# A change to a kernel

A Trainium2 kernel in Tile. Each change is traced through the code before it is run; then its result is given, and at the end why.

## The inputs

From the reference program:

~~~python
kernel_name = 'mk_flamingo_gated_d1_seqx_r2_6b4097'
~~~

The reference program's inputs, by name, type and shape:

~~~text
x: float32 [16, 224, 512]
ctx_768: float32 [16, 750, 384]
mask_BxS2_bk0: bool [16, 750]
g_xattn: float32 [1]
g_ffn: float32 [1]
L0_xattn_W_q: float32 [512, 512]
L0_xattn_W_k: float32 [384, 512]
L0_xattn_W_v: float32 [384, 512]
L0_xattn_W_o: float32 [512, 512]
L0_xattn_b_o: float32 [512]
L0_ffn_w1: float32 [2048, 512]
L0_ffn_b1: float32 [2048]
L0_ffn_w2: float32 [512, 2048]
L0_ffn_b2: float32 [512]
~~~

## The kernel

This version passes the check below. Parts that the changes do not touch are left out, as marked.

~~~python
from contextlib import ExitStack
import concourse.bass as bass
import concourse.tile as tile
from concourse import mybir
from concourse.masks import make_identity
from concourse._compat import with_exitstack
F32 = mybir.dt.float32
BF16 = mybir.dt.bfloat16
AF = mybir.ActivationFunctionType
ALU = mybir.AluOpType
AX = mybir.AxisListType
HEADS = 8
DH = 64
EPS = 1e-5
FMAX = 3.4028234663852886e38
RND = 12582912.0
GROUP = 4
CAPS = (192,) * 8 + (128,) * 8
F8 = mybir.dt.float8e4
def order_batches(ctx, tc, sh, mask, x, context):
    nc = tc.nc
    P = 128
    B, J = mask.shape
    S = x.shape[1]
    NJ = 6
    TJ = J // NJ
    const = sh.const
    sel = ctx.enter_context(tc.tile_pool(name="sel", bufs=1))
    ps = ctx.enter_context(tc.tile_pool(name="ps_sel", bufs=1, space=bass.MemoryType.PSUM))
    m8 = sel.tile([B, J], mask.dtype, name="m8")
    nc.sync.dma_start(m8, mask)
    m = sel.tile([B, J], BF16, name="m")
    def numbers(tile, pattern, base, step):
        nc.gpsimd.iota(
            tile, pattern=pattern, base=base, channel_multiplier=step, allow_small_or_imprecise_dtypes=True
        )
    number = sel.tile([B, 1], F32, name="number")
    numbers(number, [[0, 1]], 0, 1)
    across = sel.tile([B, B], F32, name="across")
    numbers(across, [[1, B]], 0, 0)
    number_of = sel.tile([B, P], F32, name="number_of")
    numbers(number_of, [[0, P]], 0, 1)
    spread_no = sel.tile([P, 4, 8], F32, name="spread_no")
    start = sel.tile([P, B], F32, name="start")
    numbers(start, [[-S, B]], 0, 0)
    at = sel.tile([P, 4, 8], F32, name="at_token")
    numbers(at, [[7 * P, 4], [P, 8]], 0, 1)
    def spread(dst, src, first, second):
        by4 = src.rearrange("p (g s) -> p g s", s=4)
        first.tensor_copy(
            dst.rearrange("p g (s two) -> p g s two", two=2), by4.unsqueeze(3).to_broadcast([P, 4, 4, 2])
        )
        first.tensor_copy(dst[96:128, :, 1:2], by4[96:128, :, 1:2])
        first.tensor_copy(dst[64:128, :, 3:4], by4[64:128, :, 2:3])
        second.tensor_copy(dst[32:64, :, 5:6], by4[32:64, :, 3:4])
        second.tensor_copy(dst[64:128, :, 5:6], by4[64:128, :, 3:4])
    sh.place = const.tile([P, 192], BF16, name="place")
    sh.place_f = const.tile([P, 320], BF16, name="place_f")
    spread(spread_no, start, nc.gpsimd, nc.gpsimd)
    nc.gpsimd.tensor_tensor(at, at, spread_no, ALU.add)
    tri = sel.tile([TJ, TJ], BF16, name="tri")
    nc.gpsimd.memset(tri, 1.0)
# ... lines 63 to 65 left out
    sh.one = one = const.tile([TJ, TJ], BF16, name="one")
    nc.gpsimd.memset(one, 1.0)
    cap = sel.tile([1, B], F32, name="cap")
    nc.gpsimd.memset(cap[:, :8], CAPS[0] + 0.5)
    nc.gpsimd.memset(cap[:, 8:], CAPS[8] + 0.5)
    kept = sel.tile([B, 1], F32, name="kept_of")
# ... lines 72 to 76 left out
    key = sel.tile([B, 1], F32, name="key")
    nc.vector.scalar_tensor_tensor(key, kept, float(B), number, ALU.mult, ALU.add)
    diag = sel.tile([B, B], F32, name="diag")
    nc.vector.tensor_scalar(diag, sh.ident[:B, :B], key, None, ALU.mult)
    pk = ps.tile([B, B], F32, name="pk")
    nc.tensor.matmul(pk, lhsT=sh.ones[:B, :B], rhs=diag, start=True, stop=True)
    above = sel.tile([B, B], F32, name="above")
    nc.vector.tensor_scalar(above, pk, key, None, ALU.is_gt)
    rank = sel.tile([B, 1], F32, name="rank")
    nc.vector.tensor_reduce(rank, above, AX.X, ALU.add)
    perm = sel.tile([B, B], F32, name="perm")
    nc.vector.tensor_scalar(perm, across, rank, None, ALU.is_equal)
    kept_bc = sel.tile([B, P], F32, name="kept_bc")
    nc.vector.tensor_scalar(kept_bc, sh.ones[:B, :], kept, None, ALU.mult)
    perm16 = sel.tile([B, B], BF16, name="perm16")
    nc.gpsimd.tensor_copy(perm16, perm)
    po = ps.tile([P, 2, B], F32, name="po")
    nc.tensor.matmul(po[:, 0, :], lhsT=kept_bc, rhs=perm, start=True, stop=True)
    nc.tensor.matmul(po[:, 1, :], lhsT=number_of, rhs=perm, start=True, stop=True)
    pm = ps.tile([P, NJ, B], F32, name="pm")
    for n in range(NJ):
        nc.tensor.matmul(pm[:TJ, n, :], lhsT=m[:, n * TJ : (n + 1) * TJ], rhs=perm16, start=True, stop=True)
    mT = sel.tile([TJ, NJ, B], BF16, name="mT")
    nc.scalar.copy(mT, pm[:TJ])
    pc = ps.tile([P, NJ, B], F32, name="pc")
# ... lines 102 to 104 left out
    sh.upto = const.tile([TJ, NJ, B], F32, name="upto")
    nc.scalar.copy(sh.upto, pc[:TJ])
    sh.slots = const.tile([P, 2, B], F32, name="slots")
    nc.vector.tensor_copy(sh.slots, po)
    odd = sel.tile([1, 2, B], F32, name="odd")
    nc.vector.tensor_tensor(odd[:, 0, :], sh.slots[0:1, 0, :], cap, ALU.is_gt)
    nc.vector.tensor_scalar(odd[:, 1, :], sh.slots[0:1, 0, :], 0.5, None, ALU.is_lt)
    odds = sel.tile([1, 1], F32, name="odds")
    nc.vector.tensor_reduce(odds, odd, AX.XY, ALU.add)
    n_odd = const.tile([1, 1], mybir.dt.int32, name="n_odd")
    nc.vector.tensor_copy(n_odd, odds)
    sh.first = const.tile([P, B], F32, name="first")
    nc.scalar.activation(sh.first, sh.slots[:, 1, :], AF.Copy, scale=float(J))
    where = sel.tile([P, 4, 8], F32, name="where")
    spread(where, sh.slots[:, 1, :], nc.vector, nc.gpsimd)
    sh.token = const.tile([P, 4, 8], mybir.dt.int32, name="token")
    nc.vector.scalar_tensor_tensor(
        sh.token.rearrange("p g t -> p (g t)"),
        where.rearrange("p g t -> p (g t)"),
        float(S),
        at.rearrange("p g t -> p (g t)"),
        ALU.mult,
        ALU.add,
# ... lines 128 to 150 left out
):
    nc = tc.nc
    P = 128
    D = x.shape[2]
    C = context.shape[2]
    FF = w1.shape[0]
    ND, NC, NF = D // P, C // P, FF // P
    sh = Shared()
    sh.FF, sh.D = FF, D
    sh.const = const = ctx.enter_context(tc.tile_pool(name="const", bufs=1))
    sh.w1_dram, sh.w2_dram = w1, w2
    sh.ident = const.tile([P, P], F32, name="ident")
    sh.ident16 = const.tile([P, P], BF16, name="ident16")
    sh.ones = const.tile([P, P], F32, name="ones")
    sh.mhalf = const.tile([P, 2], F32, name="mhalf")
    sh.wk = const.tile([P, NC, D], F32, name="wk_sb")
    sh.wv = const.tile([P, NC, D], F32, name="wv_sb")
    sh.wq = const.tile([P, ND, D], F32, name="wq_sb")
    sh.wo = const.tile([P, ND, D], F32, name="wo_sb")
    sh.w1T = const.tile([P, ND, FF], F8, name="w1T")
    sh.w2T = const.tile([P, NF, D], F8, name="w2T")
    sh.bo = const.tile([P, D], F32, name="bo_bc")
    sh.b1 = const.tile([P, FF], F32, name="b1_bc")
    sh.b2 = const.tile([P, D], F32, name="b2_bc")
    sh.tgates = const.tile([P, 2], F32, name="tgates")
    gates = const.tile([P, 2], F32, name="gates")
    nc.gpsimd.memset(sh.ones, 1.0)
    make_identity(nc, sh.ident)
    with ExitStack() as stage:
        order_batches(stage, tc, sh, mask, x, context)
    nc.vector.tensor_copy(sh.ident16, sh.ident)
    nc.gpsimd.memset(sh.mhalf, -0.5)
    nc.sync.dma_start(sh.wq, w_q.rearrange("(c p) i -> p c i", p=P))
    nc.sync.dma_start(sh.wk, w_k.rearrange("(c p) i -> p c i", p=P))
    nc.sync.dma_start(sh.wv, w_v.rearrange("(c p) i -> p c i", p=P))
    nc.sync.dma_start(gates[:, 0:1], g_xattn.partition_broadcast(P))
    nc.sync.dma_start(gates[:, 1:2], g_ffn.partition_broadcast(P))
    nc.scalar.activation(sh.tgates, gates, AF.Tanh)
    def late_loads(crossed):
        nc.sync.dma_start(sh.bo, b_o.partition_broadcast(P))
        nc.sync.dma_start(sh.b2, b2.partition_broadcast(P))
        by = w_o.rearrange("(c p) i -> p c i", p=P)
        if crossed:
            h = P // 2
            nc.sync.dma_start(sh.wo[:, 0:2, :], by[:, 0:2, :])
            nc.sync.dma_start(sh.wo[:h, 2:4, :], by[h:, 2:4, :])
            nc.sync.dma_start(sh.wo[h:, 2:4, :], by[:h, 2:4, :])
        else:
            nc.sync.dma_start(sh.wo, by)
        nc.sync.dma_start(sh.b1, b1.partition_broadcast(P))
    with tc.If(sh.n_odd == 0) as few:
        with ExitStack() as stage:
# ... lines 203 to 207 left out
def ternary_weights(tc, sh, gen, evict):
    nc = tc.nc
    P = 128
    FF, D = sh.FF, sh.D
    w1, w2, w1T, w2T, ones, ident16, const = sh.w1_dram, sh.w2_dram, sh.w1T, sh.w2T, sh.ones, sh.ident16, sh.const
    inv_sw = []
    with tc.tile_pool(name="prep", bufs=2) as prep:
        NPC = 4
        W = FF * D // P // NPC
        for wi, wsrc in enumerate((w1, w2)):
            raws = []
            sums = const.tile([P, NPC], F32, name=f"wsums_{wi}")
            for k in range(NPC):
                raw = prep.tile([P, W], F32, tag="raw", name=f"raw_{wi}_{k}", bufs=6)
                rows = wsrc.shape[0] // NPC
                nc.sync.dma_start(
                    raw.rearrange("p (a d) -> p a d", d=wsrc.shape[1]),
                    wsrc[k * rows : (k + 1) * rows, :].rearrange("(a p) d -> p a d", p=P),
                )
                nc.vector.tensor_reduce(
                    sums[:, k : k + 1], raw, AX.X, ALU.add, apply_absolute_value=True
                )
                raws.append(raw)
            tot = const.tile([P, 1], F32, name=f"wtot_{wi}")
            nc.vector.tensor_reduce(tot, sums, AX.X, ALU.add)
            pt = gen([P, 1], F32, f"wtotp_{wi}")
            nc.tensor.matmul(pt, lhsT=ones, rhs=tot, start=True, stop=True)
            mean = const.tile([P, 1], F32, name=f"wmean_{wi}")
            nc.vector.tensor_scalar(mean, pt, 1.0 / (FF * D), 1e-5, ALU.mult, ALU.max)
            sw = const.tile([P, 1], F32, name=f"sw_{wi}")
            nc.vector.reciprocal(sw, mean)
            isw = const.tile([P, 1], F32, name=f"isw_{wi}")
            nc.vector.reciprocal(isw, sw)
            inv_sw.append(isw)
            for k in range(NPC):
                raw = raws[k]
                nc.vector.tensor_scalar(raw, raw, sw, -1.0, ALU.mult, ALU.max)
                nc.vector.tensor_scalar(raw, raw, 1.0, RND, ALU.min, ALU.add)
                wq16 = prep.tile([P, W], BF16, tag="wq16", name=f"wq16_{wi}_{k}")
                nc.scalar.activation(wq16, raw, AF.Copy, bias=-RND)
                if wi == 0:
                    for half in range(2):
                        pt = gen([P, 2, 4, P], BF16, f"w1p_{k}_{half}")
                        for dd in range(2):
                            for a in range(4):
                                at = a * D + (2 * half + dd) * P
                                nc.tensor.transpose(pt[:, dd, a, :], wq16[:, at : at + P], ident16)
                        evict(
                            w1T[:, 2 * half : 2 * half + 2, k * 4 * P : (k + 1) * 4 * P],
                            pt.rearrange("p d a f -> p d (a f)"),
                        )
                else:
                    for half in range(2):
                        pt = gen([P, 8, P], BF16, f"w2p_{k}_{half}")
                        for f in range(8):
                            at = (8 * half + f) * P
                            nc.tensor.transpose(pt[:, f, :], wq16[:, at : at + P], ident16)
                        evict(w2T[:, 8 * half : 8 * half + 8, k * P : (k + 1) * P], pt)
    return inv_sw
def dense_path(ctx, tc, sh, x, context, mask, out):
    nc = tc.nc
    P = 128
    B, S, D = x.shape
    _, J, C = context.shape
    FF = sh.FF
    NQ = 2
    TQ = S // NQ
    NJ = 6
    TJ = J // NJ
    JH = J // 2
    ND = D // P
    NC = C // P
    NF = FF // P
    NP = HEADS // 2
    NB = 512
    ident, ident16, mhalf = sh.ident, sh.ident16, sh.mhalf
    wk_sb, wv_sb, wq_sb, wo_sb, w1T, w2T = sh.wk, sh.wv, sh.wq, sh.wo, sh.w1T, sh.w2T
    bo_bc, b1_bc, b2_bc, tgates = sh.bo, sh.b1, sh.b2, sh.tgates
    bo_bc, b1_bc, b2_bc, tgates = bo_bc[:TQ], b1_bc[:TQ], b2_bc[:TQ], tgates[:TQ]
    pa = ctx.enter_context(tc.tile_pool(name="pa", bufs=1))
    ps_sim = ctx.enter_context(tc.tile_pool(name="ps_sim", bufs=2, space=bass.MemoryType.PSUM))
    ps_gen = ctx.enter_context(tc.tile_pool(name="ps_gen", bufs=3, space=bass.MemoryType.PSUM))
    ps_av = ctx.enter_context(tc.tile_pool(name="ps_av", bufs=1, space=bass.MemoryType.PSUM))
    turn = [0]
    def evict(dst, src):
        turn[0] += 1
        kind = {"saturate": False} if dst.dtype == F8 else {}
        if turn[0] % 2:
            nc.vector.tensor_copy(dst, src, **kind)
        else:
            nc.scalar.copy(dst, src, **kind)
    def gen(shape, dtype, name):
        return ps_gen.tile(shape, dtype, tag="gen", name=name)
    def load_context(b):
        ctx_sb = pa.tile([TJ, NJ, C], F32, tag="ctx", name=f"ctx_{b}")
        nc.sync.dma_start(ctx_sb, context[b].rearrange("(n p) c -> p n c", p=TJ))
        return ctx_sb
    ctx0 = load_context(0)
    live = {}
    def steps_context(b, ctx_sb=None):
        st = live.setdefault(b, {})
        def load():
            st["ctx"] = ctx_sb if ctx_sb is not None else load_context(b)
            st["ctxT"] = pa.tile([P, NC, J], F32, tag="ctxT", name=f"ctxT_{b}")
            st["kT"] = pa.tile([P, NP, J], F32, tag="kv", name=f"kT_{b}", bufs=3)
        def trans(c, h):
            pt = gen([P, JH], F32, f"ctxp_{b}_{c}_{h}")
            for n in range(3):
                nc.tensor.transpose(
                    pt[:, n * TJ : (n + 1) * TJ],
                    st["ctx"][:, 3 * h + n, c * P : (c + 1) * P],
                    ident[:TJ, :TJ],
                )
            evict(st["ctxT"][:, c, h * JH : (h + 1) * JH], pt)
        def keys(p, h):
            pk = gen([P, JH], F32, f"kp_{b}_{p}_{h}")
            for c in range(NC):
                nc.tensor.matmul(
                    pk,
                    lhsT=wk_sb[:, c, p * P : (p + 1) * P],
                    rhs=st["ctxT"][:, c, h * JH : (h + 1) * JH],
                    start=(c == 0),
                    stop=(c == NC - 1),
                )
            evict(st["kT"][:, p, h * JH : (h + 1) * JH], pk)
        steps = [load]
        steps += [lambda c=c, h=h: trans(c, h) for h in range(2) for c in range(NC)]
        steps += [lambda p=p, h=h: keys(p, h) for p in range(NP) for h in range(2)]
        return steps
    def values(b):
        st = live[b]
        v_sb = pa.tile([TJ, NJ, D], F32, tag="kv", name=f"v_{b}", bufs=3)
        for n in range(NJ):
            pv = gen([TJ, D], F32, f"vp_{b}_{n}")
            for c in range(NC):
# ... lines 343 to 348 left out
                )
            evict(v_sb[:, n, :], pv)
        st["v"] = v_sb
    for step in steps_context(0, ctx0):
        step()
    values(0)
    inv_sw = ternary_weights(tc, sh, gen, evict)
    pb = ctx.enter_context(tc.tile_pool(name="pb", bufs=1))
    def small(name, n=1):
        return pb.tile([TQ, n], F32, tag=f"s{n}", name=name, bufs=24 if n == 1 else 4)
    def rsqrt_into(dst, src, scale):
        nc.gpsimd.tensor_scalar(dst, src, scale, EPS, ALU.mult, ALU.add)
        nc.gpsimd.tensor_tensor(dst, dst, mhalf[:TQ, 0:1], ALU.pow)
    def layernorm(dst, src, name):
        stats = small(f"bs_{name}", 6)
        nc.vector.bn_stats(stats, src)
        mv = small(f"mv_{name}", 2)
        nc.vector.bn_aggr(mv, stats)
        rstd = small(f"rs_{name}")
        rsqrt_into(rstd, mv[:, 1:2], 1.0)
        nc.vector.tensor_scalar(dst, src, mv[:, 0:1], rstd, ALU.subtract, ALU.mult)
    def row(name):
        return pb.tile([TQ, D], F32, tag="row", name=name, bufs=4)
    def steps_query(b):
        st = live.setdefault(b, {})
        def load():
            st["y"] = []
            for q in range(NQ):
                y = pb.tile([TQ, D], F32, tag="y", name=f"y_{b}_{q}", bufs=2 * GROUP + 2)
                nc.sync.dma_start(y, x[b, q * TQ : (q + 1) * TQ, :])
                st["y"].append(y)
            mb = pb.tile([TQ, J], F32, tag="mask", name=f"mask_{b}", bufs=2)
            nc.gpsimd.dma_start(mb, mask[b].partition_broadcast(TQ))
            nc.gpsimd.tensor_scalar(mb, mb, -1.0, FMAX, ALU.add, ALU.mult)
            st["mask"] = mb
            st["qT"] = pb.tile([P, NP, S], F32, tag="qT", name=f"qT_{b}", bufs=2)
            st["xn"] = []
        def norm(q):
            xn = row(f"xn_{b}_{q}")
            layernorm(xn, st["y"][q], f"x_{b}_{q}")
            st["xn"].append(xn)
        def trans(q):
            if q == 0:
                st["xnT"] = pb.tile([P, ND, S], F32, tag="xnT", name=f"xnT_{b}", bufs=1)
            pt = gen([P, ND, TQ], F32, f"xnp_{b}_{q}")
            for d in range(ND):
                nc.tensor.transpose(
                    pt[:, d, :], st["xn"][q][:, d * P : (d + 1) * P], ident[:TQ, :TQ]
                )
            evict(st["xnT"][:, :, q * TQ : (q + 1) * TQ], pt)
        def query(p):
            pq = gen([P, S], F32, f"qp_{b}_{p}")
            for d in range(ND):
                nc.tensor.matmul(
                    pq,
                    lhsT=wq_sb[:, d, p * P : (p + 1) * P],
                    rhs=st["xnT"][:, d, :],
                    start=(d == 0),
                    stop=(d == ND - 1),
                )
            nc.scalar.mul(st["qT"][:, p, :], pq, DH**-0.5)
        steps = [load]
        steps += [lambda q=q: norm(q) for q in range(NQ)]
        steps += [lambda q=q: trans(q) for q in range(NQ)]
        steps += [lambda p=p: query(p) for p in range(NP)]
        return steps
    def scores(b, q, p):
        st = live[b]
        sims = [
            ps_sim.tile([TQ, 2, NB], F32, tag="sim", name=f"sim_{b}_{q}_{p}_{j}") for j in range(2)
# ... lines 419 to 428 left out
        if p == 0:
            st["sum", q] = pb.tile([TQ, HEADS], F32, tag="sum", name=f"sum_{b}_{q}", bufs=3)
        probs = []
        for j in range(2):
            pr = pb.tile([TQ, J], F32, tag="p", name=f"p_{b}_{q}_{p}_{j}", bufs=4)
# ... lines 434 to 450 left out
    def weighted(b, q, p, probs):
        st = live[b]
        pT = []
        for g in range(3):
# ... lines 455 to 460 left out
            t = pb.tile([TJ, 4, TQ], F32, tag="pT", name=f"pT_{b}_{q}_{p}_{g}", bufs=4)
            evict(t, pt)
            pT.append(t)
        if p == 0:
            st["av", q] = ps_av.tile([TQ, D], F32, tag="av", name=f"av_{b}_{q}")
# ... lines 466 to 476 left out
        if p == NP - 1:
            rec = pb.tile([TQ, HEADS], F32, tag="sum", name=f"rec_{b}_{q}", bufs=3)
# ... lines 479 to 487 left out
    def project(b, q):
        st = live[b]
        pt = gen([P, ND, TQ], F32, f"xop_{b}_{q}")
# ... lines 491 to 494 left out
        xoT = pb.tile([P, ND, TQ], F32, tag="pT", name=f"xoT_{b}_{q}", bufs=4)
        evict(xoT, pt)
        po = gen([TQ, D], F32, f"op_{b}_{q}")
        for d in range(ND):
# ... lines 499 to 520 left out
    def ffn_norm(b, q):
        nm = f"{b}_{q}"
        f = {}
        xn = row(f"fx_{nm}")
        layernorm(xn, live[b]["y"][q], f"f_{nm}")
        xq = pb.tile([TQ, D], BF16, tag="xq", name=f"xq_{nm}", bufs=2)
        r, sa, f["c1"] = quant_scales(xn, small(f"ss1_{nm}"), xq, D, inv_sw[0], f"1_{nm}")
        nc.vector.tensor_scalar(xn, xn, r, sa, ALU.mult, ALU.mult)
        nc.vector.tensor_scalar(xq, xn, RND, -RND, ALU.add, ALU.add)
        f["xq"] = xq
        return f
    def ffn_up(b, q, f):
        nm = f"{b}_{q}"
        pt = gen([P, ND, TQ], BF16, f"xqp_{nm}")
        for d in range(ND):
            nc.tensor.transpose(pt[:, d, :], f["xq"][:, d * P : (d + 1) * P], ident16[:TQ, :TQ])
        xqT = pb.tile([P, ND, TQ], BF16, tag="xqT", name=f"xqT_{nm}", bufs=2)
        evict(xqT, pt)
        h = pa.tile([TQ, FF], F32, tag="kv", name=f"h_{nm}", bufs=3)
        for g in range(FF // (2 * NB)):
            ph = ps_sim.tile([TQ, 2, NB], F32, tag="sim", name=f"hp_{nm}_{g}")
            for i in range(2):
                at = (2 * g + i) * NB
                for d in range(ND):
                    nc.tensor.matmul(
                        ph[:, i, :],
                        lhsT=xqT[:, d, :],
                        rhs=w1T[:, d, at : at + NB],
                        start=(d == 0),
                        stop=(d == ND - 1),
# ... lines 551 to 556 left out
        hq = pb.tile([TQ, FF], BF16, tag="hq", name=f"hq_{nm}", bufs=2)
# ... lines 558 to 562 left out
    def ffn_down(b, q, f):
        nm = f"{b}_{q}"
        hqT = pb.tile([P, NF, TQ], BF16, tag="hqT", name=f"hqT_{nm}", bufs=1)
        for g in range(NF // 8):
            pt = gen([P, 8, TQ], BF16, f"hqp_{nm}_{g}")
            for i in range(8):
                at = (8 * g + i) * P
                nc.tensor.transpose(pt[:, i, :], f["hq"][:, at : at + P], ident16[:TQ, :TQ])
            evict(hqT[:, 8 * g : 8 * g + 8, :], pt)
        po = gen([TQ, D], F32, f"fp_{nm}")
        for k in range(NF):
            nc.tensor.matmul(
                po, lhsT=hqT[:, k, :], rhs=w2T[:, k, :], start=(k == 0), stop=(k == NF - 1)
            )
        o = row(f"fo_{nm}")
        nc.vector.scalar_tensor_tensor(o, po, f["c2"], b2_bc, ALU.mult, ALU.add)
        nc.vector.scalar_tensor_tensor(o, o, tgates[:, 1:2], live[b]["y"][q], ALU.mult, ALU.add)
        nc.sync.dma_start(out[b, q * TQ : (q + 1) * TQ, :], o)
    for step in steps_query(0):
        step()
    NU = NQ * NP
    for g0 in range(0, B, GROUP):
# ... lines 585 to 587 left out
        todo = []
        late = []
        for i, (b, q, p) in enumerate(units):
            if q == 0 and p == 0:
# ... lines 592 to 599 left out
            after = scores(*units[i + 1]) if i + 1 < len(units) else None
            while late:
                project(*late.pop())
            weighted(b, q, p, probs)
            if p == NP - 1:
                late.append((b, q))
            probs = after
        while late:
            project(*late.pop())
        tiles = [(b, q) for b in batches for q in range(NQ)]
        f = {0: ffn_norm(*tiles[0])}
# ... lines 611 to 619 left out
def compact_path(ctx, tc, sh, x, context, out, late_loads):
    nc = tc.nc
    P = 128
    B, S, D = x.shape
    _, J, C = context.shape
    FF = sh.FF
    NQ = 2
    TQ = S // NQ
    NJ = 6
    TJ = J // NJ
    ND = D // P
    NC = C // P
    NF = FF // P
    NP = HEADS // 2
    NB = 512
    NTOK = B * S // P
    RING = 4 * S
    I32 = mybir.dt.int32
    I16 = mybir.dt.int16
    ident, ident16 = sh.ident, sh.ident16
    w1T, w2T = sh.w1T, sh.w2T
    pa = ctx.enter_context(tc.tile_pool(name="pa", bufs=1))
    ps_sim = ctx.enter_context(tc.tile_pool(name="ps_sim", bufs=2, space=bass.MemoryType.PSUM))
    ps_gen = ctx.enter_context(tc.tile_pool(name="ps_gen", bufs=4, space=bass.MemoryType.PSUM))
    load = {"v": 0.0, "s": 0.0}
    latest = {}
    def evict(dst, src, cols):
        kind = {"saturate": False} if dst.dtype == F8 else {}
        v, s = 80 + 1.2 * cols, 90 + 1.0 * cols
        if load["v"] + v <= load["s"] + s:
            load["v"] += v
            latest["v"] = nc.vector.tensor_copy(dst, src, **kind).ins
        else:
            load["s"] += s
            latest["s"] = nc.scalar.copy(dst, src, **kind).ins
    def gen(shape, dtype, name):
        return ps_gen.tile(shape, dtype, tag="gen", name=name)
    def wide(shape, dtype, name):
        return ps_sim.tile(shape, dtype, tag="sim", name=name)
    def numbers(tile, pattern, base, step):
        nc.gpsimd.iota(
            tile, pattern=pattern, base=base, channel_multiplier=step, allow_small_or_imprecise_dtypes=True
        )
    def pow_half(dst):
        nc.gpsimd.tensor_tensor(dst, dst, sh.mhalf[:, : dst.shape[1]], ALU.pow)
    def small(name, n=2):
        return pa.tile([P, n], F32, tag=f"s{n}", name=name, bufs=24 if n == 2 else 6)
    def token(t):
        return sh.token[:, t // 7, t % 7 : t % 7 + 1]
    x_rows = x.rearrange("b s d -> (b s) d")
    out_rows = out.rearrange("b s d -> (b s) d")
    def fetch_x(dst, t):
        nc.gpsimd.indirect_dma_start(
            out=dst,
            out_offset=None,
            in_=x_rows,
            in_offset=bass.IndirectOffsetOnAxis(ap=token(t), axis=0),
            bounds_check=B * S - 1,
            oob_is_err=False,
        )
    live = [{} for _ in range(B + 1)]
    kctx = context.rearrange("b j c -> (b j) c")
    def rows_of(s, t):
        return min(CAPS[s] - t * P, P)
    def select(s):
# ... lines 685 to 687 left out
        ind = pa.tile([TJ, NJ, 192], BF16, tag="ind", name=f"ind_{s}", bufs=1)
# ... lines 689 to 702 left out
        keys = pa.tile([P, 2], I32, tag="keys", name=f"keys_{s}", bufs=3)
# ... lines 704 to 714 left out
        mb = pa.tile([TQ, 320], F32, tag="mask", name=f"mask_{s}", bufs=1)
# ... lines 716 to 720 left out
    def gather(s):
        st = live[s]
        nt = 2 if CAPS[s] > P else 1
        kept = pa.tile([P, 2, C], F32, tag="ctx", name=f"ctx_{s}", bufs=2)
# ... lines 725 to 735 left out
    def context_pieces(s):
# ... lines 737 to 739 left out
        def trans(c0, c1):
            if c0 == 0:
                st["ctxT"] = pa.tile([P, NC, 192], F32, tag="ctxT", name=f"ctxT_{s}", bufs=1)
                st["kT"] = pa.tile([P, NP, 320], F32, tag="kT", name=f"kT_{s}", bufs=2)
                st["v"] = pa.tile([P, D], F32, tag="v", name=f"v_{s}", bufs=2)
            pt = gen([P, c1 - c0, cap], F32, f"ctxp_{s}_{c0}")
            for c in range(c0, c1):
                for t in range(nt):
# ... lines 748 to 752 left out
                    )
            evict(st["ctxT"][:, c0:c1, :cap], pt, (c1 - c0) * cap)
        def keys(p0):
            pk = gen([P, 2, cap], F32, f"kp_{s}_{p0}")
            for p in (p0, p0 + 1):
                for c in range(NC):
# ... lines 759 to 764 left out
                    )
            evict(st["kT"][:, p0 : p0 + 2, :cap], pk, 2 * cap)
            if cap > P:
                evict(st["kT"][DH:, p0 : p0 + 2, 192:], pk[DH:, :, :P], 2 * P)
        def values():
            pv = gen([P, D], F32, f"vp_{s}")
            for c in range(NC):
                nc.tensor.matmul(
                    pv, lhsT=st["ctxT"][:, c, :P], rhs=sh.wv[:, c, :], start=(c == 0), stop=(c == NC - 1)
                )
            evict(st["v"], pv, D)
        def values_rest():
            pv = gen([P, NP, DH], F32, f"vr_{s}")
# ... lines 778 to 787 left out
            st["v_rest"] = pa.tile([P, NP, DH], F32, tag="v_rest", name=f"v_rest_{s}", bufs=2)
            evict(st["v_rest"], pv, D // 2)
        pieces = [(0.5 * nt, lambda: trans(0, 2)), (0.3 * nt, lambda: trans(2, 3))]
        pieces += [(0.01 * cap, lambda p=p: keys(p)) for p in (0, 2)]
        pieces.append((1.5, values))
        if nt > 1:
# ... lines 794 to 796 left out
    def fetch(i):
        xp = pa.tile([P, 2, D], F32, tag="x", name=f"x_{i}", bufs=3)
        for k in range(2):
            fetch_x(xp[:, k, :], 2 * i + k)
        normed[i] = xp
# ... lines 802 to 820 left out
    def norm_first(k):
        xp = normed[0]
        st = small(f"bs_x0_{k}", 6)
        nc.vector.bn_stats(st, xp[:, k, :])
        mv = small(f"mv_x0_{k}", 4)
        nc.vector.bn_aggr(mv[:, :2], st)
        rstd = small(f"rs_x0_{k}")
        nc.vector.tensor_scalar(rstd[:, :1], mv[:, 1:2], EPS, None, ALU.add)
        power = nc.gpsimd.tensor_tensor(rstd[:, :1], rstd[:, :1], sh.mhalf[:, :1], ALU.pow)
        nc.vector.tensor_scalar(xp[:, k, :], xp[:, k, :], mv[:, 0:1], rstd[:, :1], ALU.subtract, ALU.mult)
        return power.ins
    def slot_xnT(s):
        if "xnT" not in live[s]:
            live[s]["xnT"] = pa.tile([P, ND, S], F32, tag="xnT", name=f"xnT_{s}", bufs=2)
        return live[s]["xnT"]
    def turn(t):
        pt = gen([P, ND, P], F32, f"xnp_{t}")
# ... lines 838 to 840 left out
        while a < (t + 1) * P:
            s = a // S
            b = min((t + 1) * P, (s + 1) * S)
            evict(
                slot_xnT(s)[:, :, a - s * S : b - s * S],
                pt[:, :, a - t * P : b - t * P],
# ... lines 847 to 849 left out
    def query_pieces(s):
        st = live[s]
        def query(p):
            if p == 0:
                st["qT"] = pa.tile([P, NP, S], F32, tag="qT", name=f"qT_{s}", bufs=2)
            pq = gen([P, 2, S], F32, f"qp_{s}_{p}")
            for i in range(2):
                for d in range(ND):
# ... lines 858 to 863 left out
                    )
            evict(st["qT"][:, p : p + 2, :], pq, 2 * S)
        pieces = [(0.4, lambda t=t: turn(t)) for t in tiles_of(s)]
        pieces += [(3.0, lambda p=p: query(p)) for p in (0, 2)]
        return pieces
    def tiles_of(s):
        return range(-(-s * S // P), -(-(s + 1) * S // P))
    def norm_pieces(s):
        pieces = []
        for t in tiles_of(s):
            if t % 2 == 0:
                pieces.append((0.0, lambda t=t: norm(t // 2)))
                if t // 2 + 2 < NTOK // 2:
                    pieces.append((0.0, lambda t=t: fetch(t // 2 + 2)))
        return pieces
    UNITS = [(q, u) for u in range(2) for q in range(NQ)]
    def scores(s, n):
# ... lines 881 to 895 left out
        probs = pa.tile([TQ, 4, 192], F32, tag="p", name=f"p_{s}_{n}", bufs=3)
        total = small(f"sum_{s}_{n}", 4)
        for i in range(2):
            for j in range(2):
                h = 2 * i + j
                nmax = pa.tile([TQ, 1], F32, tag="nm", name=f"nm_{s}_{n}_{h}", bufs=12)
# ... lines 902 to 930 left out
    def turn_probs(s, n):
# ... lines 932 to 935 left out
        if n == 0:
            st["pT"] = pa.tile([P, 12, S], F32, tag="pT", name=f"pT_{s}", bufs=1)
        pt = gen([P, 4, TQ], F32, f"ptp_{s}_{n}")
        for h in range(4):
            c = CAPS[s] - P if h % 2 else 0
            nc.tensor.transpose(pt[:, h, :], probs[:, h, c : c + P], ident[:TQ, :TQ])
        evict(st["pT"][:, 4 * u : 4 * u + 4, cols], pt, 4 * TQ)
        if CAPS[s] > P:
            pt = gen([P, 2, TQ], F32, f"ptr_{s}_{n}")
            for i in range(2):
# ... lines 946 to 948 left out
                )
            evict(st["pT"][:, 8 + 2 * u : 10 + 2 * u, cols], pt, 2 * TQ)
    xoT = pa.tile([P, NP, RING], F32, name="xoT")
    def weighted(s):
# ... lines 953 to 955 left out
        by = av[:, :, : 2 * S].rearrange("p a (i q) -> p a i q", i=2)
# ... lines 957 to 968 left out
        if rest:
            for i in range(2):
                for a in range(2):
                    p = 2 * a + i
                    for j in range(2):
# ... lines 974 to 981 left out
                        )
        at = (s % 4) * S
        for a in range(2):
            evict(xoT[:, 2 * a : 2 * a + 2, at : at + S], by[:, a], 2 * S)
    def attention_pieces(s):
        a = 4.0 if CAPS[s] > P else 2.6
        t = 0.8 if CAPS[s] > P else 0.5
        c = 1.4 if CAPS[s] > P else 1.0
        def both(n):
            scores(s, n)
            scores(s, n + 1)
        def wait():
            pass
        pieces = [(3.0, wait)]
        pieces += [(t, lambda n=n: turn_probs(s, n)) for n in (0, 1)]
        pieces += [(c, lambda: both(2)), (3.0, wait)]
        pieces += [(t, lambda n=n: turn_probs(s, n)) for n in (2, 3)]
        pieces += [(1.0, wait), (a, lambda: weighted(s))]
        return pieces
    pairs = {}
    late = {}
    def residual(i):
        f = pairs[i] = {}
        f["y"] = y = late["rows"].tile([P, 2, D], F32, tag="y", name=f"y_{i}", bufs=3)
        for k in range(2):
            fetch_x(y[:, k, :], 2 * i + k)
        for k in range(2):
            nc.gpsimd.tensor_tensor(y[:, k, :], y[:, k, :], sh.bo, ALU.add)
    def project(i, k):
        y = pairs[i]["y"]
        at = (2 * i + k) * P % RING
        po = gen([P, D], F32, f"op_{i}_{k}")
        for d in range(ND):
            nc.tensor.matmul(
                po, lhsT=xoT[:, d, at : at + P], rhs=sh.wo[:, d, :], start=(d == 0), stop=(d == ND - 1)
            )
        nc.vector.scalar_tensor_tensor(y[:, k, :], po, sh.tgates[:, 0:1], y[:, k, :], ALU.mult, ALU.add)
        load["v"] += 700
    def quantiser(amax, part, least, name):
        k = small(f"k_{name}")
        nc.vector.tensor_scalar(k[:, part], amax[:, part], least, 1.0 / 127.0, ALU.max, ALU.mult)
        nc.vector.reciprocal(k[:, part], k[:, part])
        load["v"] += 300
        return k
    def unquantiser(amax, r, part, isw, name):
        c = small(f"c_{name}")
        nc.gpsimd.tensor_tensor(c[:, part], amax[:, part], r[:, part], ALU.mult)
        nc.gpsimd.tensor_scalar(c[:, part], c[:, part], 1e-5, None, ALU.max)
        nc.gpsimd.tensor_scalar(c[:, part], c[:, part], isw, None, ALU.mult)
        return c
    def normalise(i, ks=(0, 1)):
# ... lines 1033 to 1037 left out
        if ks[0] == 0:
            f["fx"] = late["rows"].tile([P, 2, D], F32, tag="hq", name=f"fx_{i}", bufs=3)
            f["xq"] = pa.tile([P, 2, D], BF16, tag="xq", name=f"xq_{i}", bufs=3)
            f["xqT"] = pa.tile([P, 2 * ND, P], BF16, tag="xq", name=f"xqT_{i}", bufs=3)
        fx, xq, xqT = f["fx"], f["xq"], f["xqT"]
        for k in ks:
            st = small(f"bs_y{name}_{k}", 6)
# ... lines 1045 to 1050 left out
        for k in ks:
            nc.vector.tensor_scalar(xq.bitcast(I16)[:, k, :], fx[:, k, :], scale[:, k : k + 1], None, ALU.mult)
        nc.vector.tensor_copy(xq[:, part, :], xq.bitcast(I16)[:, part, :])
        nc.sync.dma_start_transpose(
            out=xqT[:, ks[0] * ND : (ks[-1] + 1) * ND, :], in_=xq[:, part, :].rearrange("p n d -> p (n d)")
        )
        r = small(f"r1_{name}")
        nc.gpsimd.tensor_scalar(r[:, part], mv[:, part, 1], 1.0 + EPS, EPS * EPS, ALU.mult, ALU.add)
        pow_half(r[:, part])
        c = unquantiser(amax, r, part, sh.isw[0], f"1_{name}")
        for k in ks:
            f["c1", k] = c[:, k : k + 1]
            nc.gpsimd.tensor_tensor(y[:, k, :], y[:, k, :], sh.b2, ALU.add)
        load["v"] += len(ks) * (850 + 340 + 667 + 450 + 220)
    def up(i, k, g):
        f = pairs[i]
        if g == 0:
            f["h", k] = pa.tile([P, FF], F32, tag="h", name=f"h_{i}_{k}", bufs=2)
        h = f["h", k]
        ph = wide([P, 2, NB], F32, f"hp_{i}_{k}_{g}")
        for n in range(2):
            at = (2 * g + n) * NB
            for d in range(ND):
                nc.tensor.matmul(
                    ph[:, n, :],
                    lhsT=f["xqT"][:, k * ND + d, :],
                    rhs=w1T[:, d, at : at + NB],
                    start=(d == 0),
                    stop=(d == ND - 1),
                )
        cols = slice(2 * g * NB, 2 * (g + 1) * NB)
        nc.vector.scalar_tensor_tensor(
            h[:, cols], ph.rearrange("t i n -> t (i n)"), f["c1", k], sh.b1[:, cols], ALU.mult, ALU.add
        )
        load["v"] += 1280
    def gelu(i, ks=(0, 1)):
        f = pairs[i]
        name = f"{i}_{ks[0]}"
        part = slice(ks[0], ks[-1] + 1)
        ss = small(f"ss_{name}")
        amax = small(f"a2_{name}")
        for k in ks:
            nc.scalar.activation(f["h", k], f["h", k], AF.Gelu)
        for k in ks:
            h = f["h", k]
            nc.vector.tensor_reduce(amax[:, k : k + 1], h, AX.X, ALU.max, apply_absolute_value=True)
            scale = quantiser(amax, slice(k, k + 1), 1e-5 * EPS**0.5, f"2_{i}_{k}")
            hq = late["rows"].tile([P, FF], BF16, tag="hq", name=f"hq_{i}_{k}", bufs=3)
            nc.vector.tensor_scalar(hq.bitcast(I16), h, scale[:, k : k + 1], None, ALU.mult)
            nc.vector.tensor_copy(hq, hq.bitcast(I16))
            f["hqT", k] = hqT = late["rows"].tile([P, NF, P], BF16, tag="hqT", name=f"hqT_{i}_{k}", bufs=2)
            nc.sync.dma_start_transpose(out=hqT, in_=hq)
        for k in ks:
            nc.scalar.activation(f["h", k], f["h", k], AF.Square, accum_out=ss[:, k : k + 1])
        r = small(f"r2_{name}")
        nc.gpsimd.tensor_scalar(r[:, part], ss[:, part], 1.0 / FF, EPS, ALU.mult, ALU.add)
        pow_half(r[:, part])
        c = unquantiser(amax, r, part, sh.isw[1], f"2_{name}")
        for k in ks:
            f["c2", k] = c[:, k : k + 1]
        load["v"] += len(ks) * (2282 + 1280 + 690)
        load["s"] += len(ks) * 2 * 1910 + 2600
    def down(i, k):
        f = pairs[i]
        po = gen([P, D], F32, f"fp_{i}_{k}")
        for n in range(NF):
            nc.tensor.matmul(
                po, lhsT=f["hqT", k][:, n, :], rhs=w2T[:, n, :], start=(n == 0), stop=(n == NF - 1)
            )
        y = f["y"][:, k, :]
        nc.vector.scalar_tensor_tensor(y, po, f["c2", k], y, ALU.mult, ALU.add)
        load["v"] += 700
        nc.gpsimd.indirect_dma_start(
            out=out_rows,
            out_offset=bass.IndirectOffsetOnAxis(ap=token(2 * i + k), axis=0),
            in_=y,
            in_offset=None,
            bounds_check=B * S - 1,
            oob_is_err=False,
        )
    NPAIR = NTOK // 2
    def up_pieces(i):
        p = []
        for k in range(2):
            p += [(1.8, lambda g=g, k=k: up(i, k, g)) for g in range(2)]
            p.append((0.0, lambda k=k: gelu(i, (k,))))
        return p
    def down_pieces(i):
        return [(3.5, lambda k=k: down(i, k)) for k in range(2)]
    def project_pieces(i):
        p = [(1.8, lambda k=k: project(i, k)) for k in range(2)]
        return p + [(0.0, lambda: normalise(i))]
    W = 1024
    NPC = FF * D // P // W
    sh.isw = [None, None]
    raws = {}
    weight_sums = []
    def load_weights(wi, c):
        raws[wi, c] = raw = late["raw"].tile([P, W], F32, tag="raw", name=f"raw_{wi}_{c}", bufs=NPC)
        if wi == 0 and c == 0:
            nc.scalar.copy(raw[0:1, 0:1], live[0]["ctx"][0:1, 0, 0:1])
        if wi == 0:
            return nc.sync.dma_start(
                raw.rearrange("p (a d) -> p a d", d=D),
                sh.w1_dram[c * 2 * P : (c + 1) * 2 * P, :].rearrange("(a p) d -> p a d", p=P),
            ).ins
        at = c % 2 * W
        return nc.sync.dma_start(raw, sh.w2_dram[c // 2 * P : (c // 2 + 1) * P, at : at + W]).ins
    def sum_weights(wi, c):
        if c == 0:
            weight_sums.append(pa.tile([P, NPC], F32, name=f"wsums_{wi}"))
        if c == 1:
            late["junk"] = pa.tile([P, FF], F32, tag="h", name=f"junk_{wi}", bufs=2)
        raw = raws[wi, c]
        if c % 2 == 0:
            nc.vector.tensor_reduce(
                weight_sums[wi][:, c : c + 1], raw, AX.X, ALU.add, apply_absolute_value=True
            )
        else:
            nc.scalar.activation(late["junk"][:, :W], raw, AF.Abs, accum_out=weight_sums[wi][:, c : c + 1])
    weight_scale = [None, None]
    def scale_weights(wi):
        tot = small(f"wtot_{wi}")
        nc.vector.tensor_reduce(tot[:, 0:1], weight_sums[wi], AX.X, ALU.add)
        pt = gen([P, 1], F32, f"wtotp_{wi}")
        nc.tensor.matmul(pt, lhsT=sh.ones, rhs=tot[:, 0:1], start=True, stop=True)
        mean = small(f"wmean_{wi}")
        nc.vector.tensor_scalar(mean[:, 0:1], pt, 1.0 / (FF * D), 1e-5, ALU.mult, ALU.max)
        sw = pa.tile([P, 1], F32, name=f"sw_{wi}")
        nc.vector.reciprocal(sw, mean[:, 0:1])
        isw = pa.tile([P, 1], F32, name=f"isw_{wi}")
        nc.vector.reciprocal(isw, sw)
        if wi == 0:
            nc.vector.tensor_scalar(isw, isw, 1.0 / 127.0, None, ALU.mult)
        else:
            nc.vector.tensor_scalar(isw, isw, sh.tgates[:, 1:2], 1.0 / 127.0, ALU.mult, ALU.mult)
        weight_scale[wi] = sw
        sh.isw[wi] = isw
    quantised = {}
    def round_weights(wi, c):
        raw = raws.pop((wi, c))
        quantised[wi, c] = w16 = pa.tile([P, W], BF16, tag="xq", name=f"w16_{wi}_{c}", bufs=3)
        nc.vector.tensor_scalar(raw, raw, weight_scale[wi], 1.0, ALU.mult, ALU.min)
        nc.vector.tensor_scalar(w16.bitcast(I16), raw, -1.0, None, ALU.max)
        nc.vector.tensor_copy(w16, w16.bitcast(I16))
        load["v"] += 1700
    def turn_weights(wi, c):
        w16 = quantised.pop((wi, c))
        pt = gen([P, 8, P], BF16, f"wp_{wi}_{c}")
        if wi == 0:
            for d in range(ND):
                for a in range(2):
                    at = a * D + d * P
                    nc.tensor.transpose(pt[:, 2 * d + a, :], w16[:, at : at + P], ident16)
            evict(w1T[:, :, c * 2 * P : (c + 1) * 2 * P], pt.rearrange("p (d a) f -> p d (a f)", d=ND), 8 * P)
        else:
            for f in range(8):
                nc.tensor.transpose(pt[:, f, :], w16[:, f * P : (f + 1) * P], ident16)
            f = c % 2 * 8
            evict(w2T[:, f : f + 8, c // 2 * P : (c // 2 + 1) * P], pt, 8 * P)
    def weight_pieces(wi):
        p = []
        if wi == 1:
            p += [(0.0, lambda: scale_weights(1))]
        for c in range(NPC + 2):
            if c < NPC:
                p += [(0.2, lambda c=c: round_weights(wi, c))]
                if wi == 0:
                    p += [(0.0, lambda c=c: load_weights(1, c))]
            if c > 1:
                p += [(0.6, lambda c=c: turn_weights(wi, c - 2))]
                if wi == 0:
                    p += [(0.0, lambda c=c: sum_weights(1, c - 2))]
        return p
    def merge(*streams):
        streams = [s for s in streams if s]
        total = [max(sum(c for c, _ in s), 0.1) for s in streams]
        done = [0.0] * len(streams)
        pos = [0] * len(streams)
        while True:
            left = [n for n in range(len(streams)) if pos[n] < len(streams[n])]
            if not left:
                return
            n = min(left, key=lambda n: done[n] / total[n])
            cost, piece = streams[n][pos[n]]
            piece()
            done[n] += cost
            pos[n] += 1
    def weave(a, b):
        outl = []
        ia = ib = 0
        while ia < len(a) or ib < len(b):
            if ib >= len(b) or (ia < len(a) and ia * len(b) <= ib * len(a)):
                outl.append(a[ia])
                ia += 1
            else:
                outl.append(b[ib])
                ib += 1
        return outl
    fetch(0)
    select(0)
    gather(0)
    select(1)
    norm_first(0)
    with tc.issue_after(norm_first(1)):
        fetch(1)
        gather(1)
        fetch(2)
    late["stage"] = ExitStack()
    late["raw"] = late["stage"].enter_context(tc.tile_pool(name="raw", bufs=1))
    with tc.issue_after(load_weights(0, 0)):
        for c in range(1, NPC):
            load_weights(0, c)
    queries, keys_values = query_pieces(0), context_pieces(0)
    for _, piece in keys_values[:2] + queries[:2]:
        piece()
    for _, piece in queries[2:3] + keys_values[2:3]:
        piece()
    with ExitStack() as behind:
        for instruction in latest.values():
            behind.enter_context(tc.issue_after(instruction))
        scores(0, 0)
        scores(0, 1)
        for _, piece in queries[3:] + keys_values[3:]:
            piece()
        for c in range(NPC):
            sum_weights(0, c)
        scale_weights(0)
        for _, piece in norm_pieces(1):
            piece()
        select(2)
        held = [sh.wo[0:1, 0, 0:1], sh.wo[0:1, 2, 0:1], sh.wo[P // 2 : P // 2 + 1, 2, 0:1]]
        for dst in held + [sh.bo[0:1, 0:1], sh.b1[0:1, 0:1], sh.b2[0:1, 0:1]]:
            nc.scalar.copy(dst, weight_sums[0][0:1, NPC - 1 : NPC])
    late_loads(True)
    projected = raised = lowered = 0
    for s in range(B):
        other = norm_pieces(s + 2) if s + 2 < B else []
        if s + 2 < B:
            other.append((0.0, lambda s=s: gather(s + 2)))
        if s + 3 < B:
            other.append((0.0, lambda s=s: select(s + 3)))
        if s + 1 < B:
            other += weave(context_pieces(s + 1), query_pieces(s + 1))
        flow = []
        if s < 2:
            flow = weight_pieces(s)
        else:
            complete = 256 * (projected + 1) <= S * s
            if projected == 0:
                nc.gpsimd.tensor_scalar(sh.bo, sh.bo, sh.tgates[:, 0:1], None, ALU.mult)
                nc.gpsimd.tensor_scalar(sh.b2, sh.b2, sh.tgates[:, 1:2], None, ALU.mult)
            if complete:
                flow.append((0.0, lambda i=projected: residual(i)))
            if raised < projected:
                flow += up_pieces(raised)
                raised += 1
            if complete:
                flow += project_pieces(projected)
                projected += 1
                if lowered < raised:
                    flow += down_pieces(lowered)
                    lowered += 1
        merge(attention_pieces(s), other, flow)
        if s == 1:
            late["stage"].close()
            late["rows"] = ctx.enter_context(tc.tile_pool(name="rows", bufs=1))
        if s + 1 < B:
            scores(s + 1, 0)
            scores(s + 1, 1)
    i = NPAIR - 1
    residual(i)
    for k in range(2):
        project(i, k)
        normalise(i, (k,))
    downs = down_pieces(i - 1) + down_pieces(i)
    for _, piece in up_pieces(i - 1):
        piece()
    for _, piece in weave(up_pieces(i), downs[:2]) + downs[2:]:
        piece()
_INS = [
    "x", "ctx_768", "mask_BxS2_bk0", "g_xattn", "g_ffn",
    "L0_xattn_W_q", "L0_xattn_W_k", "L0_xattn_W_v", "L0_xattn_W_o", "L0_xattn_b_o",
    "L0_ffn_w1", "L0_ffn_b1", "L0_ffn_w2", "L0_ffn_b2",
]
_OUTS = [((16, 224, 512), "float32")]
def kernel(**inputs):
    import numpy as _np
    import concourse.bacc as _bacc
    import concourse.tile as _tile
    from concourse import mybir as _mybir
    from concourse.bass_utils import run_bass_kernel_spmd as _run
    nc = _bacc.Bacc("TRN2", target_bir_lowering=False, num_devices=1)
    arrays, args = {}, []
    for name in _INS:
        a = _np.ascontiguousarray(inputs[name])
        arrays[f"in_{name}_dram"] = a
        args.append(nc.dram_tensor(f"in_{name}_dram", a.shape, _mybir.dt.from_np(a.dtype), kind="ExternalInput").ap())
    for i, (shape, dtype) in enumerate(_OUTS):
        dt = _mybir.dt.from_np(_np.dtype(dtype))
        args.append(nc.dram_tensor(f"out_{i}_dram", shape, dt, kind="ExternalOutput").ap())
    with _tile.TileContext(nc) as tc:
        flamingo_gated_kernel(tc, *args)
    r = _run(nc, [arrays], core_ids=[0])
    got = tuple(r.results[0][f"out_{i}_dram"] for i in range(len(_OUTS)))
    return got[0]
~~~

## The check

Each version is built for the chip and then run in the instruction-level simulator with its race detector on. The run must end, and the outputs must be finite and agree with the reference within bounds. A version can fail by a data race, a semaphore race, a deadlock, NaN or inf, wrong values, a read of memory that it has not written, or a refusal by the build. The simulator fills memory that was never written with NaN and refuses most reads of bytes that still belong to an earlier tile. Tile gives a tile its slot at its first write; tiles of one tag take their slots in the order in which the code first writes them, while other ready work may be reordered; a deadlock over slots is found when the kernel is built.

## Change 1, to the kernel above

~~~diff
--- before.py
+++ after.py
@@ -1196,18 +1196,14 @@
         load["v"] += 1700
     def turn_weights(wi, c):
         w16 = quantised.pop((wi, c))
-        pt = gen([P, 8, P], BF16, f"wp_{wi}_{c}")
+        wT = late["raw"].tile([P, 8, P], BF16, tag="wT", name=f"wT_{wi}_{c}", bufs=2)
+        nc.sync.dma_start_transpose(out=wT, in_=w16)
         if wi == 0:
-            for d in range(ND):
-                for a in range(2):
-                    at = a * D + d * P
-                    nc.tensor.transpose(pt[:, 2 * d + a, :], w16[:, at : at + P], ident16)
-            evict(w1T[:, :, c * 2 * P : (c + 1) * 2 * P], pt.rearrange("p (d a) f -> p d (a f)", d=ND), 8 * P)
+            dst = w1T[:, :, c * 2 * P : (c + 1) * 2 * P].rearrange("p d (a f) -> p a d f", a=2)
+            evict(dst, wT.rearrange("p (a d) f -> p a d f", a=2), 8 * P)
         else:
-            for f in range(8):
-                nc.tensor.transpose(pt[:, f, :], w16[:, f * P : (f + 1) * P], ident16)
             f = c % 2 * 8
-            evict(w2T[:, f : f + 8, c // 2 * P : (c // 2 + 1) * P], pt, 8 * P)
+            evict(w2T[:, f : f + 8, c // 2 * P : (c // 2 + 1) * P], wT, 8 * P)
     def weight_pieces(wi):
         p = []
         if wi == 1:
@@ -1218,7 +1214,7 @@
                 if wi == 0:
                     p += [(0.0, lambda c=c: load_weights(1, c))]
             if c > 1:
-                p += [(0.6, lambda c=c: turn_weights(wi, c - 2))]
+                p += [(0.2, lambda c=c: turn_weights(wi, c - 2))]
                 if wi == 0:
                     p += [(0.0, lambda c=c: sum_weights(1, c - 2))]
         return p
~~~

### Trace

1. The diff by hunk.
 - Hunk 1, `turn_weights`: the PSUM tile `pt = gen(...)` goes; SBUF tile `wT` [128, 8, 128] BF16 comes, pool `late["raw"]`, tag `wT`, 2 slots.
 - Hunk 1: eight PE transposes go; one `nc.sync.dma_start_transpose(out=wT, in_=w16)` comes.
 - Hunk 1, `wi == 0`: the destination view of `w1T` becomes `p a d f`; the source is `wT` viewed the same way.
 - Hunk 1, `wi == 1`: `evict` reads `wT` instead of `pt`.
 - Hunk 2: the piece cost goes from 0.6 to 0.2, which changes the interleaving in `merge`.

2. Does the DMA transpose lay blocks out as the PE transposes did? A surviving caller fixes the convention: `dma_start_transpose(out=hqT, in_=hq)` with `hq` [128, 2048] and `hqT` [128, 16, 128], then `lhsT=f["hqT", k][:, n, :]` against `w2T[:, n, :]`. So `out[p, n, t] = in[t, 128 n + p]`. Here `wT[p, j, t] = w16[t, 128 j + p]`, j from 0 to 7, and block j is what `transpose` of `w16[:, j*P:(j+1)*P]` produced.

3. Are the `w1` indices right? The removed code read column `a * D + d * P`, with D = 512, so j = 4a + d. The new source view `(a d)` with a=2 makes d=4 and j = 4a + d. First block: a=0, d=0, j=0. Middle: a=0, d=3, j=3, column 384. Last: a=1, d=3, j=7, column 896. The destination at [a, d, f] is `w1T[:, d, c*256 + a*128 + f]`. The old path put `pt[:, 2d+a, f]` at d, a*128+f of the same slice. Each of the 1024 columns goes to the same place; for c=7 the slice is 1792 to 2048. Both shapes are [128, 2, 4, 128].

4. Are the `w2` indices right? Old: `pt[:, f, :]` from column f*128, so j = f. New: `wT` directly, to `w2T[:, f:f+8, ...]` with `f = c % 2 * 8`. At c=0 that is 0..7 and columns 0..127; at c=3, 8..15 and 128..255; at c=7, 8..15 and 384..511. The content is the same.

5. Are the operands legal? The Trainium skill's DMA page asks for HWDGE, an SBUF destination, a 2-byte dtype, a partition count multiple of 16 and 32-byte alignment. The issue is on `nc.sync`, the destination is SBUF, BF16 is 2 bytes, there are 128 partitions, and slots are padded to 32 bytes. The eviction has partition plus three free dimensions, as `spread` also has in its copies. `dst.dtype == F8` still holds on the rearranged view, so `saturate=False` is still passed. Values are -1, 0 and 1, exact in FP8.

6. Who writes `wT` before its read? The transpose fills all 8*128 elements of each partition, and `evict` reads them afterwards; Tile orders that by the tile's accesses. `w16` is fully written by `nc.vector.tensor_copy(w16, w16.bitcast(I16))` before the transpose. The next writer of that slot, three `xq` allocations later, must wait for the DMA's read. A removed wait was PE to evict through the `gen` tile; its replacement is the DMA's completion.

7. Can two transposing streams overlap? All transposes in the printed code, `normalise`, `gelu` and this one, are on `nc.sync`, and the skill's DMA page describes corruption only between different streams. The first `normalise` is also at s >= 2. The gathers on GpSimd shown here are plain indirect copies. No second stream appears.

8. Can slots or the SP queue lock? In `weight_pieces(0)`, trip c does round(c), load(1,c), turn(c-2). c=0: w16_0, `raw_1_0` takes the slot that `raw_0_0` gives back after its rounding. c=2: round 2 takes the third `xq` slot, then wT_0. c=3: round 3 needs the slot of w16_0, freed by transpose 0, which comes earlier in the code. c=4: wT_2 needs the slot of wT_0, freed by evict 0, also earlier. On SP, load(1,c) waits only for round(0,c), and transpose c-2 waits for round c-2 and evict c-4; neither needs a later SP entry. c=8 and 9 do only turns 6 and 7. `weight_pieces(1)` repeats this with no loads. Every wait points backwards.

9. Is the pool open whenever `turn_weights` runs? `late["raw"]` is entered before the batch loop; weight pieces run inside `merge` for s=0 and s=1; `late["stage"].close()` follows the s=1 merge. The last wT use comes before it. `rows` then reuses the space under Tile's release tracking.

10. Is there room? Growth is 2 × 2048 = 4096 B per partition.
 - C=384 follows from the pieces `trans(0, 2)`, `trans(2, 3)`; FF=2048 makes NPC = 8.
 - `const`: wk+wv 12288, wq+wo+w1T+w2T 32768, bo+b1+b2 12288, ident, ident16 and ones 1280, place and the small rest about 2432: about 61056.
 - `pa`: small tiles 1152, ind 2304, keys 96, mask 1280, ctx 6144, ctxT 2304, kT 10240, v 4096, v_rest 2048, x 12288, xnT 7168, qT 7168, p 9216, nm 384, pT 10752, xoT 14336, xq 6144, h 16384, scalars about 192: about 113696.
 - `raw`: 8 × 4096 = 32768, now 36864.
 - Total 211616 against about 208 KiB, leaving about 1.2 KiB. `rows` needs 12288 + 12288 + 8192 = 32768, below the new peak. Left-out lines of `select`, `norm` and `scores` could hold small tiles; they are not guessed at. On printed lines it fits, narrowly.

11. Does the new cost matter? `merge` changes only the interleaving between streams; order inside weight_pieces stays, so `quantised.pop` finds its entry, and `sh.isw` is set as before. `gen` has fewer users, which adds no wait.

12. Weighing. Layout, legality, lifetime and slot order all close. The riskiest new access is the `wT` read for `w1T`, closed by `wT.rearrange("p (a d) f -> p a d f", a=2)` matching column `a * D + d * P`. The remaining doubt is the narrow SBUF margin. The forecast is a pass.

Verdict before the run: it passes the check (chance of passing: 77 in 100).

### Result

The version passed the check. It also gave the right result on a Trainium2 chip.

## Why change 1 passed

A near version deadlocked:

~~~text
DeadlockException: Deadlock detected!
Tile x_5_913 (needed by I-916, InstDMACopy from kernel.py::672) is waiting for a slot of tag 'x' of pool 'pa' (bufs=3); all of that tag's slots are held by x_2_305, x_3_492, x_4_550.
Tile wT_0_0_643 (needed by I-644, InstDmaTransposeAnt from kernel.py::1200) is waiting for a slot of tag 'xq' of pool 'pa' (bufs=3); all of that tag's slots are held by w16_0_0_598, w16_0_1_604, w16_0_2_620.
Tile raw_1_3_726 (needed by I-727, InstDMACopy from kernel.py::1158) is waiting for a slot of tag 'raw' of pool 'raw' (bufs=8); all of that tag's slots are held by raw_0_3_322, raw_0_4_324, raw_0_5_326, raw_0_6_328, raw_0_7_330, raw_1_0_602, raw_1_1_618, raw_1_2_641.
[cut]
~~~

From that version to this one:

~~~diff
--- before.py
+++ after.py
@@ -1197,5 +1197,5 @@
     def turn_weights(wi, c):
         w16 = quantised.pop((wi, c))
-        wT = pa.tile([P, 8, P], BF16, tag="xq", name=f"wT_{wi}_{c}", bufs=3)
+        wT = late["raw"].tile([P, 8, P], BF16, tag="wT", name=f"wT_{wi}_{c}", bufs=2)
         nc.sync.dma_start_transpose(out=wT, in_=w16)
         if wi == 0:
~~~

The tightest place is the three `xq` slots, of tag `xq` in `pa`. `weight_pieces` runs `round_weights` for c = 0, 1 and 2 before `turn_weights(wi, 0)`, because turns start at `if c > 1`. When the first transpose is due, w16_0, w16_1 and w16_2 fill all three slots. w16_0 gives up its slot only after `dma_start_transpose` has read it, so that transpose must be able to write elsewhere.

The line that allows it is `wT = late["raw"].tile(..., tag="wT", ..., bufs=2)`. wT_0 takes a free slot, the transpose runs, and w16_3 gets w16_0's slot. wT_2 needs wT_0's slot, which the earlier `evict` frees.

The near version differs in that line alone: `tag="xq"`. Its message shows the cycle: wT_0_0 waits, and the holders are w16_0_0, w16_0_1 and w16_0_2. Tile found this while building. The wait of raw_1_3 likely follows: raw_0_3 is held until its rounding, which needs an `xq` slot. The x_5 entry is likely a consequence too.

The block order also holds: j = 4a + d matches the removed `a * D + d * P`, and the check and the chip run both gave the right result. The rule comes from the code and the message.

The trace in hindsight. The forecast was right, by step 8: it walks the `xq` slots, with w16_2 taking the third and transpose 0 freeing w16_0 for round 3. One slip there: "c=8 and 9 do only turns 6 and 7". Those trips also call `sum_weights(1, 6)` and `sum_weights(1, 7)`, since `wi == 0` adds them after each turn; this adds no slot wait.

Step 10 recounts to 61056 + 113696 + 36864 = 211616 of about 212,800 bytes. It left the hidden lines of `select`, `norm` and `scores` out, and the build passing settles that doubt. The layout of the DMA transpose, inferred in step 2 from `hqT`, is settled by the right result in the simulator and on the chip.

To carry over. When a PE transpose into PSUM becomes a DMA transpose into a pool tile, count the slots of the output's tag at the first transpose: if its sources already fill that tag and none of them is freed before that transpose has run, then, with that order kept, the output needs another tag or the tag needs more slots.
